# A change to a kernel

A Trainium2 kernel in raw Bass. Each change is traced through the code before it is run; then its result is given, and at the end why.

## The inputs

From the reference program:

~~~python
kernel_name = 'mk_conv_seq_d2_conv_nchw128_9ff37a'
~~~

The reference program's inputs, by name, type and shape:

~~~text
x: float32 [16, 128, 56, 56]
L0_conv_pos_w: float32 [128, 1, 3, 3]
L0_conv_pos_b: float32 [128]
L0_conv_ln1_g: float32 [128]
L0_conv_ln1_b: float32 [128]
L0_conv_qkv_w: float32 [128, 384]
L0_conv_qkv_b: float32 [384]
L0_conv_lepe_w: float32 [128, 1, 5, 5]
L0_conv_lepe_b: float32 [128]
L0_conv_wo_w: float32 [128, 128]
L0_conv_wo_b: float32 [128]
L0_conv_ln2_g: float32 [128]
L0_conv_ln2_b: float32 [128]
L0_conv_mlp_w1: float32 [128, 384]
L0_conv_mlp_b1: float32 [384]
L0_conv_mlp_w2: float32 [384, 128]
L0_conv_mlp_b2: float32 [128]
L1_conv_conv_w: float32 [128, 128, 3, 3]
L1_conv_conv_b: float32 [128]
L1_conv_gn_w: float32 [128]
L1_conv_gn_b: float32 [128]
L1_conv_in_proj_w: float32 [64, 16]
L1_conv_conv1d_w: float32 [32, 1, 4]
L1_conv_conv1d_b: float32 [32]
L1_conv_x_proj_w: float32 [33, 32]
L1_conv_dt_proj_w: float32 [32, 1]
L1_conv_dt_proj_b: float32 [32]
L1_conv_A_log: float32 [32, 16]
L1_conv_D: float32 [32]
L1_conv_out_proj_w: float32 [16, 32]
~~~

## The kernel

This version passes the check below. Parts that the changes do not touch are left out, as marked.

~~~python
from contextlib import ExitStack
import concourse.bass as bass
from concourse import mybir
FP32 = mybir.dt.float32
BF16 = mybir.dt.bfloat16
U32 = mybir.dt.uint32
ALU = mybir.AluOpType
ACT = mybir.ActivationFunctionType
AXX = mybir.AxisListType.X
IMGS, C, H, W = 16, 128, 56, 56
PIX = H * W
NWIN, WS = 7, 8
WPIX = WS * WS
P2 = NWIN * NWIN
STRIP = WS * W
HEADS, HD, TOPK = 4, 32, 4
SCALE = float(C) ** -0.5
MLP = 3
POS_TAPS, LEPE_TAPS = 9, 25
T, K, DI, NS, G = 8, 16, 32, 16, 4
# ... lines 21 to 23 left out
ONE = 1
TOK = T * C
HALF = NS // 2
NB = IMGS // G
EPS_LN, EPS_GN = 1e-6, 1e-5
_V = {}
def _columns():
    at = 0
    for name, n in (("pos_w", 9), ("pos_b", 1), ("g1", 1), ("b1", 1), ("qkv_b", 3), ("lepe_w", 25), ("lepe_b", 1),
                    ("wo_b", 1), ("g2", 1), ("b2", 1), ("mb1", 3), ("mb2", 1), ("conv_b", 1), ("gn_w", 1), ("gn_b", 1),
                    ("c1b", 1), ("dtb", 1), ("D", 1), ("alog", NS), ("headmask", 4), ("rowmask", 2)):
        _V[name] = (at, n)
        at += n
    return at
NV = _columns()
def layer0(nc, d, x3_dram, ys_dram):
    ctx = ExitStack()
    with ctx:
        def sb(name, shape, dt=FP32):
            return ctx.enter_context(nc.sbuf_tensor(name, shape, dt))
        sems = []
# ... lines 45 to 62 stand in the diff
        xpad = sb("xpad", [C, H + 2, W + 2])
        x1 = sb("x1", [C, H, W])
        qs = sb("qs", [C, P2, WPIX])
        ks = sb("ks", [C, P2 * WPIX])
# ... lines 67 to 74 stand in the diff
        lnv = sb("lnv", [C, STRIP])
        rstd = sb("rstd", [C, 2, STRIP])
        xn = sb("xn", [C, 2, NWIN, WPIX])
        xw = sb("xw", [C, P2])
        qw = sb("qw", [C, 2, P2])
        lg = sb("lg", [P2, P2])
# ... lines 81 to 103 stand in the diff
        s_cen = sem("s_cen")
        s_sq = sem("s_sq")
        s_var = sem("s_var")
# ... lines 107 to 111 left out
        s_qk = sem("s_qk")
        s_v = sem("s_v")
        s_xw = sem("s_xw")
        s_qw = sem("s_qw")
        s_qwe = sem("s_qwe")
# ... lines 117 to 124 stand in the diff
        s_ri = sem("s_ri")
# ... lines 126 to 137 stand in the diff
        s_h = sem("s_h")
        s_g = sem("s_g")
        s_y2 = sem("s_y2")
# ... lines 141 to 145 left out
        s_x3o = sem("s_x3o")
        s_yso = sem("s_yso")
        def v(name, i=0, n=1, rows=slice(None)):
# ... lines 149 to 172 stand in the diff
            sp.dma_start(wconv[:, :, :], d["conv_w"]).then_inc(s_w, 16)
            sp.wait_ge(s_zero, ONE + 1)
            def load(image):
                sp.dma_start(xpad[:, 1:H + 1, 1:W + 1],
                             d["x"][bass.ds(image, 1)].rearrange("a c h w -> c (a h) w")).then_inc(s_x, 16)
            load(0)
            with sp.Fori(0, NB) as bq:
                with sp.Fori(0, G) as bg:
                    b = bq * G + bg
                    sp.wait_ge(s_top, ONE + 3 * (b + 1))
                    sp.dma_start(ixrow[0:1, :].rearrange("a (p k) -> a p k", k=TOPK), ix8[:, 0:TOPK]
                                 ).then_inc(s_ix, 16)
# ... lines 185 to 204 stand in the diff
            sp.wait_ge(s_x3o, ONE + 16 * IMGS)
            sp.wait_ge(s_x, ONE + 16 * (IMGS + 1))
        @block.gpsimd
        def _(pool):
            for x in sems:
                pool.sem_inc(x, ONE)
            nc.gpsimd.memset(vpad[:, :, :], 0.0)
            nc.gpsimd.memset(ysb[:, :], 0.0)
# ... lines 213 to 259 stand in the diff
            act.wait_ge(s_w, ONE + 16 * N_W)
            act.wait_ge(s_fold, ONE + 1)
            for j in range(3):
                nc.scalar.activation(fb[:, j:j + 1], bank[0][:, j:j + 1], ACT.Identity, bias=v("qkv_b", j))
            for j in range(3):
# ... lines 265 to 270 stand in the diff
                nc.scalar.activation(sq[:, s % 2], bank[s % 2][:, 0:STRIP], ACT.Square).then_inc(s_sq, 1)
                act.wait_ge(s_var, ONE + n)
                nc.scalar.activation(lnv[:, :], bank[2][:, 0:STRIP], ACT.Ln, bias=epsc[:, 0:1]).then_inc(s_ln, 1)
                act.wait_ge(s_ln, ONE + n)
# ... lines 275 to 298 stand in the diff
                    act.preload_act_table_set("natural_log_exp_and_others")
                    norm(b, 0, 0)
                    for s in range(SN):
                        if s + 1 < SN:
# ... lines 303 to 309 stand in the diff
                    act.wait_ge(s_qw, ONE + 2 * b + 2)
# ... lines 311 to 334 stand in the diff
                        act.wait_ge(s_x3, ONE + b * SN + s + 1)
                        nc.scalar.activation(x3pad[:, 1 + WS * s:1 + WS * (s + 1), 1:W + 1],
                                             x1[:, WS * s:WS * (s + 1), :], ACT.Copy).then_inc(s_pad, 1)
                    for s in range(SN):
                        for j in range(MLP):
# ... lines 340 to 342 left out
                            nc.scalar.activation(hid[:, s % 2, j], bank[3 + j][:, 0:STRIP], ACT.Gelu,
                                                 bias=fb[:, 3 + j:4 + j]).then_inc(s_g, 1)
# ... lines 345 to 349 left out
                    for s in range(SN):
                        act.wait_ge(s_cv, ONE + b * SN + s + 1)
                        p = bank[s % 2]
                        at = s * STRIP
# ... lines 354 to 356 left out
                        if n < STRIP:
                            nc.scalar.activation(ysb[up, 0:WPIX], p[lo, n:STRIP], ACT.Identity,
                                                 bias=v("conv_b", rows=lo))
                        nc.scalar.activation(ysb[up, WPIX + at:WPIX + at + STRIP], p[up, 0:STRIP], ACT.Identity,
                                             bias=v("conv_b", rows=up)).then_inc(s_ys, 1)
                    act.wait_ge(s_ys, ONE + SN * (b + 1))
                    act.dma_start(ys_dram[bass.ds(bq, 1), :, :, bass.ds(bg, 1), :].rearrange("q j c g p -> c (q j g) p"),
# ... lines 364 to 366 left out
        def _(dve):
            dve.wait_ge(s_w, ONE + 16 * N_W)
            dve.wait_ge(s_fold, ONE + 1)
            nc.vector.tensor_scalar(out=wqkv[:, :], in0=wqkv[:, :], scalar1=v("g1"), scalar2=None, op0=ALU.mult)
            nc.vector.tensor_scalar(out=w1[:, :], in0=w1[:, :], scalar1=v("g2"), scalar2=None, op0=ALU.mult)
            nc.vector.tensor_scalar(out=wc1[:, :], in0=v("pos_w", 4), scalar1=1.0, scalar2=None, op0=ALU.add
                                    ).then_inc(s_prep, 1)
# ... lines 374 to 422 stand in the diff
                    dve.wait_ge(s_x, ONE + 16 * (b + 1))
                    dve.wait_ge(s_x3o, ONE + 16 * b)
                    dve.wait_ge(s_pad, ONE + SN * b)
                    nc.vector.tensor_scalar(out=x1[:, :, :], in0=xpad[:, 1:H + 1, 1:W + 1], scalar1=wc1[:, 0:1],
                                            scalar2=v("pos_b"), op0=ALU.mult, op1=ALU.add).then_inc(s_pos, 1)
                    n = 1
                    for k, (dy, dx) in enumerate(PTAPS):
                        if (dy, dx) == (0, 0):
                            continue
                        dve.wait_ge(s_pos, ONE + b * POS_TAPS + n)
                        nc.vector.scalar_tensor_tensor(
                            out=x1[:, :, :], in0=xpad[:, 1 + dy:1 + dy + H, 1 + dx:1 + dx + W],
                            scalar=v("pos_w", k), in1=x1[:, :, :], op0=ALU.mult, op1=ALU.add).then_inc(s_pos, 1)
# ... lines 436 to 438 left out
                    def normalise(s):
# ... lines 440 to 442 left out
                        nc.vector.tensor_tensor(out=xn[:, s % 2].rearrange("c w (y x) -> c w y x", y=WS),
                                                in0=by_window(bank[s % 2][:, 0:STRIP]), in1=by_window(rstd[:, s % 2]),
                                                op=ALU.mult).then_inc(s_xn, 1)
                    normalise(0)
                    for s in range(SN):
# ... lines 448 to 450 left out
                        nc.vector.tensor_reduce(out=xw[:, NWIN * s:NWIN * (s + 1)], in_=xn[:, s % 2], axis=AXX,
                                                op=ALU.add).then_inc(s_xw, 1)
                        dve.wait_ge(s_q, ONE + b * 3 * SN + 3 * s + 3)
                        nc.vector.tensor_scalar(
                            out=vpad[:, 2 + WS * s:2 + WS * (s + 1), 2:2 + W].rearrange("c y (w x) -> c w y x", x=WS),
                            in0=bank[5][:, 0:STRIP].rearrange("c (w y x) -> c w y x", w=NWIN, y=WS),
                            scalar1=fb[:, 2:3], scalar2=None, op0=ALU.add).then_inc(s_v, 1)
                        for j, (w0, w1_) in enumerate(((0, 4), (4, 7))):
                            dve.wait_ge(s_vt, ONE + b * 2 * SN + 2 * s + j + 1)
                            nc.vector.tensor_copy(vt[:, (NWIN * s + w0) * C:(NWIN * s + w1_) * C],
                                                  bank[6 + j][0:WPIX, 0:(w1_ - w0) * C]).then_inc(s_v, 1)
                    dve.wait_ge(s_lg, ONE + b + 1)
                    nc.vector.tensor_copy(lg[:, :], bank[0][0:P2, 128:128 + P2]).then_inc(s_top, 1)
                    dve.wait_ge(s_top, ONE + 3 * b + 1)
                    dve.sem_inc(s_gate, 1)
                    nc.vector.max(out=mx8[:, :], in_=lg[:, :]).then_inc(s_top, 1)
                    dve.wait_ge(s_top, ONE + 3 * b + 2)
                    dve.wait_ge(s_ix, ONE + 16 * b)
# ... lines 469 to 489 stand in the diff
                        nc.vector.scalar_tensor_tensor(out=xs, in0=bank[6 + s % 2][:, 0:STRIP], scalar=v("wo_b"),
                                                       in1=xs, op0=ALU.add, op1=ALU.add).then_inc(s_x2, 1)
                    residual(0)
                    residual(1)
                    for s in range(SN):
# ... lines 495 to 497 left out
                        nc.vector.tensor_tensor(out=xn2[:, NWIN * s:NWIN * (s + 1), :].rearrange("c w k -> c (w k)"),
                                                in0=bank[s % 2][:, 0:STRIP], in1=rstd[:, s % 2], op=ALU.mult
                                                ).then_inc(s_xn2, 1)
                    for s in range(SN):
# ... lines 502 to 504 left out
                        nc.vector.scalar_tensor_tensor(out=xs, in0=bank[6 + s % 2][:, 0:STRIP], scalar=v("mb2"),
                                                       in1=xs, op0=ALU.add, op1=ALU.add).then_inc(s_x3, 1)
        @block.tensor
        def _(pe):
            pe.wait_ge(s_w, ONE + 16 * N_W)
# ... lines 510 to 514 left out
            pe.wait_ge(s_fb, ONE + 1)
# ... lines 516 to 518 left out
            with pe.Fori(0, NB) as bq:
                with pe.Fori(0, G) as bg:
# ... lines 521 to 540 left out
                    for s in range(SN):
# ... lines 542 to 545 left out
                        for j in range(3):
                            if s == 0:
                                pe.wait_ge(s_g, ONE + b * MLP * SN)
                            elif j < 2:
                                pe.wait_ge(s_qk, ONE + b * 2 * SN + 2 * (s - 1) + j + 1)
                            else:
                                pe.wait_ge(s_v, ONE + b * 3 * SN + 3 * (s - 1) + 1)
# ... lines 553 to 556 left out
                        for j, (w0, w1_) in enumerate(((0, 4), (4, 7))):
                            if s == 0:
                                pe.wait_ge(s_x3, ONE + b * SN)
                            else:
                                pe.wait_ge(s_v, ONE + b * 3 * SN + 3 * (s - 1) + 2 + j)
                            for w in range(w0, w1_):
                                m = nc.tensor.matmul(bank[6 + j][0:WPIX, (w - w0) * C:(w - w0 + 1) * C],
# ... lines 564 to 566 left out
                    for j in range(2):
                        nc.tensor.matmul(bank[0][:, 64 * j:64 * j + P2], wqkv[:, j * C:(j + 1) * C], xw[:, :],
                                         start=True, stop=True).then_inc(s_qw, 1)
# ... lines 570 to 638 stand in the diff
                    for s in range(SN):
                        if s + 2 < SN:
# ... lines 641 to 672 left out
def sequences(nc, d, ys_dram, xr_dram):
    ctx = ExitStack()
    with ctx:
        def sb(name, shape, dt=FP32):
            return ctx.enter_context(nc.sbuf_tensor("b_" + name, shape, dt))
        sems = []
        def sem(name):
            sems.append(ctx.enter_context(nc.semaphore("b_" + name)))
            return sems[-1]
# ... lines 682 to 687 left out
        vec = sb("vec", [C, NV])
        ident = sb("ident", [C, C])
# ... lines 690 to 705 left out
        sp_ = sb("sp", [C, TOK])
# ... lines 707 to 720 left out
        s_w = sem("w")
# ... lines 722 to 744 left out
        s_use = sem("use")
# ... lines 746 to 752 left out
        s_o = sem("o")
        s_oe = sem("oe")
        s_os = sem("os")
        def v(name, i=0, n=1):
            at = _V[name][0] + i
            return vec[:, at:at + n]
        N_W = 10
# ... lines 760 to 762 left out
        DIRECT = (0, 2, 4)
        SLOTS = (("p", 0), ("p", 1), ("p", 2), ("b", 0), ("b", 1), ("b", 2), ("b", 3), ("b", 4), ("p", 3), ("b", 5),
# ... lines 765 to 800 left out
        def _(sp):
            for dst, src in ((vec, "vecs"), (ident, "ident"), (wx, "wx"), (wz, "wz"), (wdt, "xp_dt"), (dtw, "dt_w"),
                             (wbc, "xp_bc"), (wout, "w_out"), (pickf, "pick")):
                sp.dma_start(dst[:, :], d[src]).then_inc(s_w, 16)
            sp.dma_start(wtap[:, :, :], d["taps"]).then_inc(s_w, 16)
            def load(n):
                sp.dma_start(yc[:, :, :], ys_dram[bass.ds(n, 1)].rearrange("a c g p -> c (a g) p")).then_inc(s_yc, 16)
# ... lines 808 to 834 left out
        def _(pool):
            for x in reversed(sems):
                pool.sem_inc(x, ONE)
            def products(n, h):
# ... lines 839 to 841 left out
                for q, i in enumerate(POOLED):
                    pool.wait_ge(s_ce, copied(n, h, q))
                    now = hh[:, half, i, :]
# ... lines 845 to 853 left out
        def _(act):
# ... lines 855 to 867 left out
            def turned(n):
                act.wait_ge(s_t, ONE + n + 1)
                nc.scalar.activation(yT[:, :, :].rearrange("c q m -> c (q m)"), misc[0][:, :], ACT.Copy).then_inc(s_te, 1)
            def copy_c(n, h, q):
                slot = SLOTS.index(("p", q))
# ... lines 873 to 892 left out
            def part(n, h, dst, ready, done):
# ... lines 894 to 915 left out
            def decay(n, h, states):
# ... lines 917 to 920 left out
                for i in states:
                    nc.scalar.activation(dA[:, h, i, :], dt[:, C:TOK], ACT.Exp,
                                         scale=negA[:, HALF * h + i:HALF * h + i + 1]).then_inc(s_a, 1)
# ... lines 924 to 944 left out
            def body(n, par):
                first, more = is_first(n), before_end(n, 1)
# ... lines 947 to 989 left out
        def _(dve):
# ... lines 991 to 1015 left out
            def states_in(n, h, i):
                slot = SLOTS.index(("b", i))
# ... lines 1018 to 1022 left out
            def states_out(n, h, q):
                slot = SLOTS.index(("d", q))
                now = hh[:, 1 - h, DIRECT[q], :]
                dve.wait_ge(s_rep, made(n, h, slot))
                nc.vector.tensor_tensor(out=now, in0=rep[slot % 2][:, :], in1=now, op=ALU.mult).then_inc(s_use, 1)
            def recur(n, h, between):
                dve.wait_ge(s_a, ONE + NS * n + HALF * (h + 1))
                dve.wait_ge(s_use, all_b(n, h))
                for j in range(STEPS):
# ... lines 1032 to 1034 left out
                    now = hh[:, h, :, C * t:C * (t + 1)]
# ... lines 1036 to 1069 left out
        def _(pe):
# ... lines 1071 to 1073 left out
            def turn(n):
# ... lines 1075 to 1117 left out
            def repeat(n, par, h, s):
# ... lines 1119 to 1130 left out
                if prior:
                    at, was = (n, h), prior[-1]
                elif is_first(n) and h == 0:
                    at = None
                else:
                    at = (n, 0) if h == 1 else (n - 1, 1)
# ... lines 1137 to 1154 left out
            def add(n, h, i):
# ... lines 1156 to 1186 left out
            def body(n, par):
                first, more = is_first(n), before_end(n, 1)
# ... lines 1189 to 1248 left out
def normalise(nc, d, x3_dram, xr_dram, out):
    ctx = ExitStack()
    with ctx:
        def sb(name, shape, dt=FP32):
            return ctx.enter_context(nc.sbuf_tensor("c_" + name, shape, dt))
        sems = []
        def sem(name):
            sems.append(ctx.enter_context(nc.semaphore("c_" + name)))
            return sems[-1]
        red = [ctx.enter_context(nc.psum_tensor(f"c_red{i}", [C, 2], FP32)) for i in range(2)]
        S = 2
        vec = sb("vec", [C, NV])
# ... lines 1261 to 1272 left out
        s_gate = sem("gate")
        s_w = sem("w")
# ... lines 1275 to 1277 left out
        s_m = sem("m")
# ... lines 1279 to 1283 left out
        def v(name):
            return vec[:, _V[name][0]:_V[name][0] + 1]
        N_W, LOADS, STATS = 2, 6, 9
# ... lines 1287 to 1409 left out
    vecs = np.concatenate([cols[n] for n in _V], axis=1)
    w_in = a[L1 + "in_proj_w"]
    wx, wz = np.zeros((2, G, K, G, DI), f32), np.zeros((2, G, K, G, DI), f32)
    taps = np.zeros((5, 2, G, K, G, DI), f32)
# ... lines 1414 to 1436 left out
    rows = np.arange(C) % 64 // 16
# ... lines 1438 to 1457 left out
~~~

## The check

Each version is built for the chip and then run in the instruction-level simulator with its race detector on. The run must end, and the outputs must be finite and agree with the reference within bounds. A version can fail by a data race, a semaphore race, a deadlock, NaN or inf, wrong values, a read of memory that it has not written, or a refusal by the build. The simulator fills memory that was never written with NaN and refuses most reads of bytes that still belong to an earlier tile.

## Change 1, to the kernel above

~~~diff
--- before.py
+++ after.py
@@ -45,18 +45,23 @@
         def sem(name):
             sems.append(ctx.enter_context(nc.semaphore(name)))
             return sems[-1]
-        bank = [ctx.enter_context(nc.psum_tensor(f"bank{i}", [C, 512], FP32)) for i in range(8)]
+        score = ctx.enter_context(nc.psum_tensor("score", [C, HEADS, 2, TOPK * WPIX], FP32))
+        turn = ctx.enter_context(nc.psum_tensor("turn", [C, 2 * HEADS, C], FP32))
+        upper = [ctx.enter_context(nc.psum_tensor(f"upper{i}", [C, 512], FP32)) for i in range(2)]
+        bank = [score[:, i].rearrange("c u k -> c (u k)") for i in range(HEADS)]
+        bank += [turn[:, HEADS * i:HEADS * (i + 1)].rearrange("c j m -> c (j m)") for i in range(2)]
+        bank += [x[:, :] for x in upper]
         vec = sb("vec", [C, NV])
         ident = sb("ident", [C, C])
         centre = sb("centre", [C, C])
         mean = sb("mean", [C, C])
-        fold = sb("fold", [C, WPIX])
         wqkv = sb("wqkv", [C, 3 * C])
         wo = sb("wo", [C, C])
         w1 = sb("w1", [C, MLP * C])
         w2 = sb("w2", [C, MLP, C])
         wconv = sb("wconv", [C, 9, C])
         fb = sb("fb", [C, 6])
+        fbq = sb("fbq", [C, 1])
         obias = sb("obias", [C, 1])
         epsc = sb("epsc", [C, 1])
         wc1 = sb("wc1", [C, 1])
@@ -67,8 +72,7 @@
         vt = sb("vt", [WPIX, P2 * C])
         vpad = sb("vpad", [C, H + 4, W + 4])
         oacc = sb("oacc", [C, H, W])
-        att = sb("att", [C, P2, WPIX])
-        xn2 = att
+        xn2 = sb("xn2", [C, P2, WPIX])
         x3pad = sb("x3pad", [C, H + 2, W + 2])
         ysb = sb("ysb", [C, SPX])
         sq = sb("sq", [C, 2, STRIP])
@@ -81,23 +85,19 @@
         mx8 = sb("mx8", [P2, 8])
         ix8 = sb("ix8", [P2, 8], U32)
         ixrow = sb("ixrow", [1, P2 * TOPK], U32)
-        qbd = sb("qbd", [C, 2, 4, WPIX])
-        nmax = sb("nmax", [C, 2, 2])
-        prob = sb("prob", [C, 2, 2, 256])
-        psums = sb("psums", [C, 2, 2])
-        rinv = sb("rinv", [C, 2, 2])
-        rmask = sb("rmask", [C, 2, 2, 2])
-        VSLOTS = 4
-        ksel = sb("ksel", [C, 2, TOPK * WPIX])
-        vsel = sb("vsel", [2 * WPIX, VSLOTS, TOPK // 2, C])
-        pT = sb("pT", [2 * WPIX, 2, 4, C])
-        on = sb("on", [C, 2, C])
+        nmax = sb("nmax", [C, 2, HEADS])
+        prob = sb("prob", [C, 2, HEADS, TOPK * WPIX])
+        psums = sb("psums", [C, 2, HEADS])
+        rinv = sb("rinv", [C, 2, HEADS])
+        SLOTS = 3
+        ksel = sb("ksel", [C, SLOTS, 2, TOPK * WPIX])
+        vsel = sb("vsel", [2 * WPIX, SLOTS, 2, TOPK // 2, C])
+        pT = sb("pT", [2 * WPIX, 2, 2 * HEADS, C])
         hid = sb("hid", [C, 2, MLP, STRIP])
         s_gate = sem("s_gate")
         s_w = sem("s_w")
         s_prep = sem("s_prep")
         s_fb = sem("s_fb")
-        s_oz = sem("s_oz")
         s_fold = sem("s_fold")
         s_x = sem("s_x")
         s_pos = sem("s_pos")
@@ -117,8 +117,8 @@
         s_lg = sem("s_lg")
         s_top = sem("s_top")
         s_ix = sem("s_ix")
-        s_bd = sem("s_bd")
-        s_vs = [sem(f"s_vs{i}") for i in range(4)]
+        s_ks = [sem(f"s_ks{i}") for i in range(SLOTS)]
+        s_vs = [sem(f"s_vs{i}") for i in range(SLOTS)]
         s_s = sem("s_s")
         s_m = sem("s_m")
         s_p = sem("s_p")
@@ -126,12 +126,9 @@
         s_pt = sem("s_pt")
         s_pte = sem("s_pte")
         s_o = sem("s_o")
-        s_on = sem("s_on")
-        s_of = sem("s_of")
+        s_nm = sem("s_nm")
         s_oa = sem("s_oa")
         s_lepe = sem("s_lepe")
-        s_lm = sem("s_lm")
-        s_la = sem("s_la")
         s_wo = sem("s_wo")
         s_x2 = sem("s_x2")
         s_xn2 = sem("s_xn2")
@@ -149,24 +146,24 @@
             at = _V[name][0] + i
             return vec[rows, at:at + n]
         SN = NWIN
-        NW = P2
-        LQ = 3
-        LROWS = H // (LQ + 1)
-        LEPES = LEPE_TAPS * LQ
-        LEAD, BODY = 5, 8
-        TAP_MUL, TAP_ADD = (0, 1, 2, 4, 5), (2, 3, 5, 6, 7)
+        PAIRS = (P2 + 1) // 2
+        def wins(p):
+            return min(2, P2 - 2 * p)
+        def rows(p):
+            return slice(0, WPIX * wins(p))
+        def gathered(b, p):
+            same = range(p % SLOTS, PAIRS, SLOTS)
+            return ONE + 16 * TOPK * (b * sum(wins(x) for x in same) + sum(wins(x) for x in same if x <= p))
         PTAPS = [(k // 3 - 1, k % 3 - 1) for k in range(POS_TAPS)]
-        N_W = 10
-        def chosen(engine, w, windows=1):
+        N_W = 9
+        def chosen(w, windows):
             return nc.values_load_multi_w_load_instructions(
-                ixrow[0:1, bass.ds(w * TOPK, TOPK * windows)], engines=[engine], min_val=0, max_val=P2 - 1,
+                ixrow[0:1, bass.ds(w * TOPK, TOPK * windows)], engines=[mybir.EngineType.SP], min_val=0, max_val=P2 - 1,
                 skip_runtime_bounds_check_because="max_index gives places among a row's P2 scores")[1]
-        def product(dx):
-            return hid[:, dx % 2].rearrange("c j p -> c (j p)")[:, 0:LROWS * W].rearrange("c (y x) -> c y x", x=W)
         block = ctx.enter_context(nc.Block())
         @block.sync
         def _(sp):
-            for dst, src in ((vec, "vecs"), (ident, "ident"), (centre, "centre"), (mean, "mean"), (fold, "fold"),
+            for dst, src in ((vec, "vecs"), (ident, "ident"), (centre, "centre"), (mean, "mean"),
                              (wqkv, "qkv_w"), (wo, "wo_w"), (w1, "mlp_w1")):
                 sp.dma_start(dst[:, :], d[src]).then_inc(s_w, 16)
             sp.dma_start(w2[:, :, :], d["mlp_w2"].rearrange("(j p) n -> p j n", p=C)).then_inc(s_w, 16)
@@ -185,20 +182,33 @@
                     sp.wait_ge(s_pos, ONE + (b + 1) * POS_TAPS)
                     load((b + 1) % IMGS)
                     sp.wait_ge(s_ix, ONE + 16 * (b + 1))
+                    sp.wait_ge(s_qk, ONE + 2 * SN * (b + 1))
                     sp.wait_ge(s_v, ONE + 3 * SN * (b + 1))
                     sp.sem_inc(s_gate, 1)
-                    def gather(w, u, at, first=False):
-                        sp.wait_ge(s_o, ONE + b * NW if first else ONE + b * NW + w - (VSLOTS - 1))
-                        for t in range(TOPK):
-                            sp.dma_start(vsel[WPIX * (t % 2):WPIX * (t % 2 + 1), u, t // 2, :],
-                                         vt[:, bass.ds(at[t] * C, C)]).then_inc(s_vs[u], 16)
-                    at = chosen(mybir.EngineType.SP, 0, LEAD)
-                    for w in range(LEAD):
-                        gather(w, w % VSLOTS, at[w * TOPK:(w + 1) * TOPK], w < VSLOTS)
-                    with sp.Fori(0, (NW - LEAD) // VSLOTS) as k:
-                        at = chosen(mybir.EngineType.SP, k * VSLOTS + LEAD, VSLOTS)
-                        for i in range(VSLOTS):
-                            gather(k * VSLOTS + i + LEAD, (LEAD + i) % VSLOTS, at[i * TOPK:(i + 1) * TOPK])
+                    def gather(slot, at):
+                        for j in range(len(at) // TOPK):
+                            for t in range(TOPK):
+                                w = at[j * TOPK + t]
+                                sp.dma_start(ksel[:, slot, j, WPIX * t:WPIX * (t + 1)],
+                                             ks[:, bass.ds(w * WPIX, WPIX)]).then_inc(s_ks[slot], 16)
+                        for j in range(len(at) // TOPK):
+                            for t in range(TOPK):
+                                w = at[j * TOPK + t]
+                                sp.dma_start(vsel[WPIX * (t % 2):WPIX * (t % 2 + 1), slot, j, t // 2, :],
+                                             vt[:, bass.ds(w * C, C)]).then_inc(s_vs[slot], 16)
+                    per = 2 * TOPK
+                    sp.wait_ge(s_o, ONE + PAIRS * b)
+                    at = chosen(0, 2 * SLOTS)
+                    for i in range(SLOTS):
+                        gather(i, at[per * i:per * (i + 1)])
+                    with sp.Fori(0, (PAIRS - 1) // SLOTS - 1) as k:
+                        at = chosen((k + 1) * 2 * SLOTS, 2 * SLOTS)
+                        for i in range(SLOTS):
+                            sp.wait_ge(s_o, ONE + b * PAIRS + k * SLOTS + i + 1)
+                            gather(i, at[per * i:per * (i + 1)])
+                    sp.wait_ge(s_o, ONE + b * PAIRS + PAIRS - SLOTS)
+                    sp.sem_inc(s_gate, 1)
+                    gather((PAIRS - 1) % SLOTS, chosen(P2 - 1, 1))
                     sp.wait_ge(s_x3, ONE + SN * (b + 1))
                     sp.dma_start(x3_dram[bass.ds(b, 1)].rearrange("a c p -> c (a p)"),
                                  x1[:, :, :].rearrange("c h w -> c (h w)")).then_inc(s_x3o, 16)
@@ -213,47 +223,6 @@
             nc.gpsimd.memset(epsc[:, :], EPS_LN)
             nc.gpsimd.memset(x3pad[:, :, :], 0.0)
             nc.gpsimd.memset(xpad[:, :, :], 0.0).then_inc(s_zero, 1)
-            pool.wait_ge(s_w, ONE + 16 * N_W)
-            def query_block(b, w, u, first):
-                at = chosen(mybir.EngineType.Pool, w)
-                if not first:
-                    pool.wait_ge(s_s, ONE + b * NW + w - 1)
-                nc.gpsimd.tensor_tensor(
-                    out=qbd[:, u], in0=qs[:, bass.ds(w, 1), :].broadcast_to([C, 4, WPIX]),
-                    in1=v("headmask", 0, 4).unsqueeze(2).broadcast_to([C, 4, WPIX]),
-                    op=ALU.mult).then_inc(s_bd, 1)
-                for t in range(TOPK):
-                    m = nc.gpsimd.tensor_copy(ksel[:, u, WPIX * t:WPIX * (t + 1)], ks[:, bass.ds(at[t] * WPIX, WPIX)])
-                m.then_inc(s_bd, 1)
-            with pool.Fori(0, NB) as bq:
-                with pool.Fori(0, G) as bg:
-                    b = bq * G + bg
-                    pool.wait_ge(s_lepe, ONE + LQ + b * LEPES)
-                    pool.wait_ge(s_wo, ONE + b * SN)
-                    pool.wait_ge(s_la, ONE + b * LEPE_TAPS)
-                    pool.sem_inc(s_gate, 1)
-                    nc.gpsimd.memset(oacc[:, :, :], 0.0).then_inc(s_oz, 1)
-                    pool.wait_ge(s_qk, ONE + 2 * SN * (b + 1))
-                    pool.wait_ge(s_ix, ONE + 16 * (b + 1))
-                    pool.sem_inc(s_gate, 1)
-                    def tap_add(dy, dx):
-                        tap = b * LEPE_TAPS + dy * 5 + dx
-                        pool.wait_ge(s_lm, ONE + tap + 1)
-                        pool.wait_ge(s_la, ONE + tap)
-                        dst = oacc[:, LQ * LROWS:H, :]
-                        nc.gpsimd.tensor_tensor(out=dst, in0=product(dx), in1=dst, op=ALU.add).then_inc(s_la, 1)
-                    for w in range(LEAD):
-                        query_block(b, w, w % 2, w < 2)
-                    pool.wait_ge(s_oz, ONE + b + 1)
-                    pool.sem_inc(s_gate, 1)
-                    with pool.Fori(0, 5) as dy:
-                        for i in range(BODY):
-                            query_block(b, dy * BODY + i + LEAD, (LEAD + i) % 2, False)
-                            if i in TAP_ADD:
-                                tap_add(dy, TAP_ADD.index(i))
-                    with pool.Fori(0, (NW - LEAD - 5 * BODY) // 2) as k:
-                        for i in range(2):
-                            query_block(b, k * 2 + i + LEAD + 5 * BODY, (LEAD + i) % 2, False)
         @block.scalar
         def _(act):
             act.wait_ge(s_zero, ONE + 1)
@@ -265,6 +234,8 @@
                 m = nc.scalar.activation(fb[:, 3 + j:4 + j], bank[0][:, 3 + j:4 + j], ACT.Identity, bias=v("mb1", j))
             m.then_inc(s_fb, 1)
             act.wait_ge(s_fb, ONE + 1)
+            nc.scalar.activation(fbq[:, :], fb[:, 0:1], ACT.Copy, scale=SCALE).then_inc(s_fb, 1)
+            act.wait_ge(s_fb, ONE + 2)
             def norm(b, s, second):
                 n = b * 2 * SN + s + SN * second + 1
                 act.wait_ge(s_cen, ONE + n)
@@ -275,24 +246,21 @@
                 if s >= 2:
                     act.wait_ge(s_xn2 if second else s_xn, b * SN + s - 1)
                 nc.scalar.activation(rstd[:, s % 2], lnv[:, :], ACT.Exp, scale=-0.5).then_inc(s_rs, 1)
-            def window(b, w, par, i=None):
-                n = b * NW + w
-                u = (par + 1) % 2
-                if i is None or 1 <= i <= NW:
-                    act.wait_ge(s_pt, ONE + n)
-                    if i is None or i >= 3:
-                        act.wait_ge(s_o, ONE + n - 2)
-                    nc.scalar.activation(pT[:, u].rearrange("k i m -> k (i m)"), bank[2 + u][:, :], ACT.Identity
-                                         ).then_inc(s_pte, 1)
-                if i is None or i < NW:
-                    u = par
-                    act.wait_ge(s_m, ONE + n + 1)
-                    if i is None or i >= 2:
-                        act.wait_ge(s_ri, ONE + 2 * n - 2)
-                    for hp in range(2):
-                        nc.scalar.activation(prob[:, u, hp], bank[u][:, 256 * hp:256 * hp + 256], ACT.Exp,
-                                             bias=nmax[:, u, hp:hp + 1], accum_out=psums[:, u, hp:hp + 1]
-                                             ).then_inc(s_p, 1)
+            def weights(b, p):
+                n, u = b * PAIRS + p, p % 2
+                act.wait_ge(s_m, ONE + n + 1)
+                if p >= 2:
+                    act.wait_ge(s_pt, ONE + n - 1)
+                for h in range(HEADS):
+                    nc.scalar.activation(prob[rows(p), u, h], score[rows(p), h, u], ACT.Exp,
+                                         bias=nmax[rows(p), u, h:h + 1], accum_out=psums[rows(p), u, h:h + 1]
+                                         ).then_inc(s_p, 1)
+            def turned(b, p):
+                n, u = b * PAIRS + p, p % 2
+                act.wait_ge(s_pt, ONE + n + 1)
+                if p >= 2:
+                    act.wait_ge(s_o, ONE + n - 1)
+                nc.scalar.activation(pT[:, u, :, rows(p)], turn[:, :, rows(p)], ACT.Copy).then_inc(s_pte, 1)
             with act.Fori(0, NB) as bq:
                 with act.Fori(0, G) as bg:
                     b = bq * G + bg
@@ -303,7 +271,8 @@
                             norm(b, s + 1, 0)
                         act.wait_ge(s_q, ONE + b * 3 * SN + 3 * s + 1)
                         nc.scalar.activation(qs[:, NWIN * s:NWIN * (s + 1), :].rearrange("c w k -> c (w k)"),
-                                             bank[3][:, 0:STRIP], ACT.Identity, bias=fb[:, 0:1]).then_inc(s_qk, 1)
+                                             bank[3][:, 0:STRIP], ACT.Identity, bias=fbq[:, 0:1], scale=SCALE
+                                             ).then_inc(s_qk, 1)
                         act.wait_ge(s_q, ONE + b * 3 * SN + 3 * s + 2)
                         nc.scalar.activation(ks[:, STRIP * s:STRIP * (s + 1)], bank[4][:, 0:STRIP],
                                              ACT.Identity, bias=fb[:, 1:2]).then_inc(s_qk, 1)
@@ -311,24 +280,11 @@
                     for j in range(2):
                         nc.scalar.activation(qw[:, j], bank[0][:, j * 64:j * 64 + P2], ACT.Identity,
                                              bias=fb[:, j:j + 1], scale=1.0 / WPIX).then_inc(s_qwe, 1)
-                    for w in range(LEAD):
-                        window(b, w, w % 2, w)
-                    def tap_multiply(dy, dx):
-                        tap = b * LEPE_TAPS + dy * 5 + dx
-                        act.wait_ge(s_la, ONE + tap if dx == 0 else ONE + tap - 1)
-                        act.sem_inc(s_gate, 1)
-                        nc.scalar.activation(product(dx), vpad[:, bass.ds(dy + LQ * LROWS, LROWS), dx:dx + W], ACT.Copy,
-                                             scale=vec[:, bass.ds(dy * 5 + dx + _V["lepe_w"][0], 1)]).then_inc(s_lm, 1)
-                    act.wait_ge(s_v, ONE + 3 * SN * (b + 1))
-                    with act.Fori(0, 5) as dy:
-                        for i in range(BODY):
-                            window(b, dy * BODY + i + LEAD, (LEAD + i) % 2)
-                            if i in TAP_MUL:
-                                tap_multiply(dy, TAP_MUL.index(i))
-                    with act.Fori(0, (NW - LEAD - 5 * BODY) // 2) as k:
-                        for i in range(2):
-                            window(b, k * 2 + i + LEAD + 5 * BODY, (LEAD + i) % 2)
-                    window(b, NW, NW % 2, NW)
+                    for p in range(PAIRS + 1):
+                        if p < PAIRS:
+                            weights(b, p)
+                        if p >= 1:
+                            turned(b, p - 1)
                     for s in range(SN):
                         norm(b, s, 1)
                     def pad(s):
@@ -374,49 +330,43 @@
             dve.wait_ge(s_fb, ONE + 1)
             nc.vector.tensor_tensor(out=obias[:, :], in0=fb[:, 2:3], in1=v("lepe_b"), op=ALU.add).then_inc(s_prep, 1)
             dve.wait_ge(s_prep, ONE + 2)
-            dve.sem_inc(s_lepe, LQ)
-            def lepe(b, dy, dx, part):
-                src = vpad[:, bass.ds(dy + part * LROWS, LROWS), dx:dx + W]
-                dst = oacc[:, part * LROWS:(part + 1) * LROWS, :]
-                dve.wait_ge(s_lepe, ONE + b * LEPES + (dy * 5 + dx) * LQ + part + 1)
-                nc.vector.scalar_tensor_tensor(out=dst, in0=src, scalar=vec[:, bass.ds(dy * 5 + dx + _V["lepe_w"][0], 1)],
-                                               in1=dst, op0=ALU.mult, op1=ALU.add).then_inc(s_lepe, 1)
-            def window(b, w, par, i=None, extra=()):
-                n = b * NW + w
-                if i is None or i < NW:
-                    u = par
-                    dve.wait_ge(s_s, ONE + n + 1)
-                    if i is None or i >= 2:
-                        dve.wait_ge(s_p, ONE + 2 * n - 2)
-                    nc.vector.tensor_reduce(out=nmax[:, u], in_=bank[u][:, :].rearrange("c (h k) -> c h k", h=2),
-                                            axis=AXX, op=ALU.max, negate=True).then_inc(s_m, 1)
-                for f in extra:
-                    f()
-                if i is None or 1 <= i <= NW:
-                    u = (par + 1) % 2
-                    dve.wait_ge(s_p, ONE + 2 * n)
-                    nc.vector.reciprocal(rinv[:, u], psums[:, u]).then_inc(s_ri, 1)
-                    dve.wait_ge(s_ri, ONE + 2 * n - 1)
-                    nc.vector.tensor_tensor(out=rmask[:, u], in0=rinv[:, u].unsqueeze(2).broadcast_to([C, 2, 2]),
-                                            in1=v("rowmask", 0, 2).unsqueeze(1).broadcast_to([C, 2, 2]),
-                                            op=ALU.mult).then_inc(s_ri, 1)
-                if i is None or 2 <= i <= NW + 1:
-                    u = par
-                    dve.wait_ge(s_ri, ONE + 2 * n - 2)
-                    dve.wait_ge(s_o, ONE + n - 1)
-                    if i is None or i >= 4:
-                        dve.wait_ge(s_of, ONE + n - 3)
-                    nc.vector.tensor_tensor(
-                        out=on[:, u].rearrange("c (a k) -> c a k", k=HD),
-                        in0=bank[4 + u][:, 0:C].rearrange("c (a k) -> c a k", k=HD),
-                        in1=rmask[:, u].rearrange("c a k -> c (a k)").unsqueeze(2).broadcast_to([C, 4, HD]),
-                        op=ALU.mult).then_inc(s_on, 1)
-                if i is None or 4 <= i <= NW + 3:
-                    u = par
-                    dve.wait_ge(s_of, ONE + n - 3)
-                    nc.vector.tensor_scalar(out=att[:, bass.ds(w - 4, 1), :].rearrange("c a k -> c (a k)"),
-                                            in0=bank[6 + u][:, 0:WPIX], scalar1=obias[:, 0:1], scalar2=None,
-                                            op0=ALU.add).then_inc(s_oa, 1)
+            def largest(b, p):
+                n, u = b * PAIRS + p, p % 2
+                dve.wait_ge(s_s, ONE + n + 1)
+                nc.vector.tensor_reduce(out=nmax[rows(p), u], in_=score[rows(p), :, u], axis=AXX, op=ALU.max,
+                                        negate=True).then_inc(s_m, 1)
+            def share(b, p):
+                n, u = b * PAIRS + p, p % 2
+                dve.wait_ge(s_p, ONE + HEADS * (n + 1))
+                nc.vector.reciprocal(rinv[rows(p), u], psums[rows(p), u]).then_inc(s_ri, 1)
+                dve.wait_ge(s_ri, ONE + n + 1)
+                for h in range(HEADS):
+                    now = prob[rows(p), u, h]
+                    m = nc.vector.tensor_scalar(out=now, in0=now, scalar1=rinv[rows(p), u, h:h + 1], scalar2=None,
+                                                op0=ALU.mult)
+                m.then_inc(s_nm, 1)
+            def lepe(b, k):
+                src = vpad[:, k // 5:k // 5 + H, k % 5:k % 5 + W]
+                if k == 0:
+                    dve.wait_ge(s_wo, ONE + b * SN)
+                    nc.vector.tensor_scalar(out=oacc[:, :, :], in0=src, scalar1=v("lepe_w"), scalar2=obias[:, 0:1],
+                                            op0=ALU.mult, op1=ALU.add).then_inc(s_lepe, 1)
+                else:
+                    dve.wait_ge(s_lepe, ONE + b * LEPE_TAPS + k)
+                    dve.wait_ge(s_oa, ONE + b * SN + merged(k))
+                    nc.vector.scalar_tensor_tensor(out=oacc[:, :, :], in0=src, scalar=v("lepe_w", k), in1=oacc[:, :, :],
+                                                   op0=ALU.mult, op1=ALU.add).then_inc(s_lepe, 1)
+            LAG = 3
+            def ended(r):
+                return (NWIN * r + NWIN - 1) // 2
+            def merged(k):
+                return len([r for r in range(SN) if ended(r) + LAG <= k])
+            def merge(b, r, taps):
+                dve.wait_ge(s_o, ONE + b * PAIRS + ended(r) + 1)
+                dve.wait_ge(s_lepe, ONE + b * LEPE_TAPS + taps)
+                dst = oacc[:, WS * r:WS * (r + 1), :].rearrange("c y (w x) -> c w y x", x=WS)
+                nc.vector.tensor_tensor(out=dst, in0=bank[6 + r % 2][:, 0:STRIP].rearrange(
+                    "c (w y x) -> c w y x", w=NWIN, y=WS), in1=dst, op=ALU.add).then_inc(s_oa, 1)
             with dve.Fori(0, NB) as bq:
                 with dve.Fori(0, G) as bg:
                     b = bq * G + bg
@@ -469,21 +419,16 @@
                     dve.sem_inc(s_gate, 1)
                     nc.vector.max_index(out=ix8[:, :], in_max=mx8[:, :], in_values=lg[:, :]).then_inc(s_top, 1)
                     dve.wait_ge(s_v, ONE + 3 * SN * (b + 1))
-                    dve.wait_ge(s_oz, ONE + b + 1)
-                    for w in range(LEAD):
-                        window(b, w, w % 2, w)
-                    with dve.Fori(0, 5) as dy:
-                        taps = [(lambda dx=dx, part=part: lepe(b, dy, dx, part)) for dx in range(5)
-                                for part in range(LQ)]
-                        per = len(taps) / BODY
-                        for i in range(BODY):
-                            window(b, dy * BODY + i + LEAD, (LEAD + i) % 2,
-                                   extra=taps[round(i * per):round((i + 1) * per)])
-                    with dve.Fori(0, (NW - LEAD - 5 * BODY) // 2) as k:
-                        for i in range(2):
-                            window(b, k * 2 + i + LEAD + 5 * BODY, (LEAD + i) % 2)
-                    for w in range(NW, NW + 4):
-                        window(b, w, w % 2, w)
+                    for p in range(PAIRS + LAG):
+                        if 1 <= p <= PAIRS:
+                            share(b, p - 1)
+                        if p < PAIRS:
+                            largest(b, p)
+                        for r in range(SN):
+                            if ended(r) + LAG == p:
+                                merge(b, r, min(p, LEPE_TAPS))
+                        if p < LEPE_TAPS:
+                            lepe(b, p)
                     def residual(s):
                         dve.wait_ge(s_wo, ONE + b * SN + s + 1)
                         xs = x1[:, WS * s:WS * (s + 1), :].rearrange("c y x -> c (y x)")
@@ -570,69 +515,60 @@
                     pe.wait_ge(s_qwe, ONE + 2 * b + 2)
                     nc.tensor.matmul(bank[0][0:P2, 128:128 + P2], qw[:, 0], qw[:, 1], start=True, stop=True
                                      ).then_inc(s_lg, 1)
-                    def window(w, par, slot, at, i=None):
-                        n = b * NW + w
-                        if i is None or 4 <= i <= NW + 3:
-                            u = par
-                            pe.wait_ge(s_on, ONE + n - 3)
-                            if i is None or i >= 6:
-                                pe.wait_ge(s_oa, ONE + n - 5)
-                            nc.tensor.matmul(bank[6 + u][:, 0:WPIX], on[:, u], fold[:, :], start=True, stop=True
-                                             ).then_inc(s_of, 1)
-                        if i is None or i < NW:
-                            u = par
-                            pe.wait_ge(s_bd, ONE + 2 * n + 2)
-                            if i is None or i >= 2:
-                                pe.wait_ge(s_p, ONE + 2 * n - 2)
-                            for hp in range(2):
-                                m = nc.tensor.matmul(bank[u][:, 256 * hp:256 * hp + 256],
-                                                     qbd[:, u, 2 * hp:2 * hp + 2].rearrange("c h k -> c (h k)"),
-                                                     ksel[:, u, :], start=True, stop=True)
-                            m.then_inc(s_s, 1)
-                        if i is None or 2 <= i <= NW + 1:
-                            u = par
-                            pe.wait_ge(s_pte, ONE + n - 1)
-                            pe.wait_ge(s_vs[slot], ONE + 16 * TOPK * (b * len(range(slot, NW, VSLOTS)) + at))
-                            if i is None or i >= 4:
-                                pe.wait_ge(s_on, ONE + n - 3)
-                            for hp in range(2):
-                                for c in range(2):
-                                    m = nc.tensor.matmul(bank[4 + u][:, 64 * hp:64 * hp + 64], pT[:, u, 2 * hp + c],
-                                                         vsel[:, slot, c, 64 * hp:64 * hp + 64],
+                    def scores(p):
+                        n, u, slot = b * PAIRS + p, p % 2, p % SLOTS
+                        pe.wait_ge(s_ks[slot], gathered(b, p))
+                        if p >= 2:
+                            pe.wait_ge(s_p, ONE + HEADS * (n - 1))
+                        for j in range(wins(p)):
+                            for h in range(HEADS):
+                                head = slice(HD * h, HD * (h + 1))
+                                m = nc.tensor.matmul(score[WPIX * j:WPIX * (j + 1), h, u], qs[head, 2 * p + j, :],
+                                                     ksel[head, slot, j, :], start=True, stop=True)
+                        m.then_inc(s_s, 1)
+                    def transposes(p):
+                        n, u = b * PAIRS + p, p % 2
+                        pe.wait_ge(s_nm, ONE + n + 1)
+                        if p >= 1:
+                            pe.wait_ge(s_pte, ONE + n)
+                        for h in range(HEADS):
+                            for c in range(2):
+                                m = nc.tensor.transpose(turn[:, 2 * h + c, rows(p)], prob[rows(p), u, h, C * c:C * (c + 1)],
+                                                        ident[rows(p), rows(p)])
+                        m.then_inc(s_pt, 1)
+                    def attend(p):
+                        n, u, slot = b * PAIRS + p, p % 2, p % SLOTS
+                        pe.wait_ge(s_pte, ONE + n + 1)
+                        pe.wait_ge(s_vs[slot], gathered(b, p))
+                        for j in range(wins(p)):
+                            r, w = divmod(2 * p + j, NWIN)
+                            if w == 0 and r >= 2:
+                                pe.wait_ge(s_oa, ONE + b * SN + r - 1)
+                            for c in range(2):
+                                for h in range(HEADS):
+                                    head = slice(HD * h, HD * (h + 1))
+                                    m = nc.tensor.matmul(bank[6 + r % 2][head, WPIX * w:WPIX * (w + 1)],
+                                                         vsel[:, slot, j, c, head],
+                                                         pT[:, u, 2 * h + c, WPIX * j:WPIX * (j + 1)],
                                                          start=(c == 0), stop=(c == 1))
-                            m.then_inc(s_o, 1)
-                        if i is None or 1 <= i <= NW:
-                            u = (par + 1) % 2
-                            pe.wait_ge(s_p, ONE + 2 * n)
-                            if i is None or i >= 3:
-                                pe.wait_ge(s_pte, ONE + n - 2)
-                            for hp in range(2):
-                                for c in range(2):
-                                    m = nc.tensor.transpose(bank[2 + u][:, C * (2 * hp + c):C * (2 * hp + c + 1)],
-                                                            prob[:, u, hp, C * c:C * (c + 1)], ident[:, :])
-                            m.then_inc(s_pt, 1)
+                        m.then_inc(s_o, 1)
                     pe.wait_ge(s_qk, ONE + 2 * SN * (b + 1))
                     pe.wait_ge(s_v, ONE + 3 * SN * (b + 1))
                     pe.sem_inc(s_gate, 1)
-                    for w in range(LEAD):
-                        window(w, w % 2, (w - 2) % VSLOTS, (w - 2) // VSLOTS + 1, w)
-                    with pe.Fori(0, (NW - LEAD) // VSLOTS) as k:
-                        for i in range(VSLOTS):
-                            w = LEAD + i - 2
-                            window(k * VSLOTS + i + LEAD, (LEAD + i) % 2, w % VSLOTS, k + w // VSLOTS + 1)
-                    for w in range(NW, NW + 4):
-                        window(w, w % 2, (w - 2) % VSLOTS, (w - 2) // VSLOTS + 1, w)
+                    for p in range(PAIRS + 2):
+                        if p < PAIRS:
+                            scores(p)
+                        if 1 <= p <= PAIRS:
+                            transposes(p - 1)
+                        if p >= 2:
+                            attend(p - 2)
                     def project(s):
                         if s >= 2:
                             pe.wait_ge(s_x2, ONE + b * SN + s - 1)
                         nc.tensor.matmul(bank[6 + s % 2][:, 0:STRIP], wo[:, :], strip_of(oacc, s),
-                                         start=True, stop=False)
-                        nc.tensor.matmul(bank[6 + s % 2][:, 0:STRIP], wo[:, :],
-                                         att[:, NWIN * s:NWIN * (s + 1), :].rearrange("c w (y x) -> c y w x", y=WS),
-                                         start=False, stop=True).then_inc(s_wo, 1)
-                    pe.wait_ge(s_oa, ONE + NW * (b + 1))
-                    pe.wait_ge(s_lepe, ONE + LQ + LEPES * (b + 1))
-                    pe.wait_ge(s_la, ONE + LEPE_TAPS * (b + 1))
+                                         start=True, stop=True).then_inc(s_wo, 1)
+                    pe.wait_ge(s_oa, ONE + SN * (b + 1))
+                    pe.wait_ge(s_lepe, ONE + LEPE_TAPS * (b + 1))
                     project(0)
                     project(1)
                     cen(0, 1)
~~~

### Trace

1. Hunks in order.
- PSUM: eight `bank{i}` become `score` [C,4,2,256] fp32 (8192 B, four banks), `turn` [C,8,128] (4096 B, two banks) and two `upper`. `bank` becomes a list of views. `fold` goes, `fbq` comes.
- `att` goes; `xn2` gets its own memory.
- `qbd`, `rmask`, `on` go; `prob`, `ksel`, `vsel`, `pT` and the statistics are reshaped; `SLOTS = 3`.
- `s_oz`, `s_bd`, `s_on`, `s_of`, `s_lm`, `s_la` go; `s_ks[3]`, `s_vs[3]`, `s_nm` come.
- Helpers `wins`, `rows`, `gathered`; `N_W = 9`.
- SP gathers `ksel` and `vsel`. Pool's loop goes.
- ACT: `fbq`, `weights`, `turned`, scaled `qs`.
- DVE: `largest`, `share`, `lepe`, `merge`.
- PE: `scores`, `transposes`, `attend`, one-matmul `project`.

2. PSUM layout. One head of `score` is 2·256·4 = 2048 B, so head h fills bank h, and both parities u lie inside that one bank. `turn` packs four 512 B slots per bank. The total is 8 banks, which fits exactly.

3. SBUF, bytes per partition. xpad 13456, x1/qs/ks 37632, vt 25088, vpad 14400, oacc and xn2 25088, x3pad 13456 make 129120. sq, lnv, rstd, xn add 12544, hid 10752, and vec with the weights 11568: 163984. prob 8192, pT 8192, ksel 6144, vsel 6144 bring 192656; small tensors about 1770. `ysb` is `[C, SPX]` with SPX left out; its printed indices reach 64 + 3136 = 3200 columns, 12800 B. About 207200 B against about 208 KiB. The known part fits by about 5.7 KB; SPX itself cannot be confirmed.

4. Loads: seven in the tuple, then `w2` and `wconv`: nine, equal to `N_W`. `fbq` is written after `act.wait_ge(s_fb, ONE + 1)` and waited for at `ONE + 2`; other waiters ask for `ONE + 1`, which still means `fb` is done.

5. SP slots. PAIRS = 25. The prologue gathers pairs 0..2; `Fori(0, 7)` gathers 3..23; the tail gathers pair 24 into slot 0. For k=0, i=0 the wait is `s_o >= ONE + 25b + 1`: pair 0 has left slot 0. For k=6, i=2 it is 25b+21, so pair 20 has left slot 2. The tail waits for 22, so pair 21 has left slot 0. Slot 0 receives 8·2+1 = 17 windows per image, the sum in `gathered`. Does another gather's early increments satisfy a wait? Refill of a slot follows `attend`, which itself waited for the full `s_vs`, after `scores` waited for the full `s_ks`; so no two fills of one slot are in flight together.

6. New sources. `ks` is ready by the added `s_qk` wait and `vt` by `s_v`. PE turns to the next image's Q/K only after consuming these gathers, so neither buffer is overwritten early. `chosen` loads 24 values at a time; the Trainium skill does not say how many registers SP has.

7. Operands of `scores`: `qs[head]` is [32,64], `ksel[head]` is [32,256], output [64,256] at partitions 64j. Row tile h always goes to bank h, so different row tiles never write one bank. `transposes` gives [128, rows]. `attend` takes K=128 and writes [32,64] to `bank[6 + r % 2]`; key 128c+p is choice t=2c+p//64, matching `vsel`'s placement. The c=0 start and c=1 accumulation concern one quadrant with only one group open.

8. SBUF reuse. `prob[u]` at p=2 is rewritten after `s_pt >= ONE+n-1`, hence after transposes(0). `psums[u]` was read before that, since `s_nm` precedes `s_pt`. `nmax[u]` is rewritten after share(p-1) saw exp p-1 complete. `pT[u]` waits for attend(p-2). `rinv` is guarded by `s_ri`. These close.

9. Accumulation in `oacc`. `ended(0)` = 3, so merge 0 comes at p=6, waits for four `s_o` and six `s_lepe`; lepe(6) then waits for one `s_oa`. The last, `ended(6)` = 24, comes at p=27, inside `range(28)`, with taps 25. PE's pair 7 starts r=2 on bank 6 and waits for merge(0). `project` waits for all seven merges and all 25 taps.

10. Can the loops lock? In trip p PE runs scores(p), transposes(p-1), attend(p-2). DVE's share(p-1) needs exp(p-1), then largest(p) needs scores(p), which PE issues before transposes(p-1). ACT's turned(p-1) needs those transposes. SP's refill for p needs attend(p-3), in PE's trip p-1. No cycle appears.

11. Now the two parities in one bank. Readers: `largest` takes `score[rows(p), :, u]`, and `weights` takes `score[rows(p), h, u]`. The writer is `matmul(score[WPIX*j:..., h, u]...)`, waiting for `s_ks` and, from p=2, `s_p >= ONE + HEADS*(n-1)`. Does this keep the writer off a bank in use? At p=1 there is only `s_ks[1]`. After scores(0), `s_s` releases largest(0), which reads columns 0..255 of banks 0..3, then four Exps; scores(1) writes columns 256..511 of the same banks and the same partitions, with no wait on either.

12. A middle trip, b=0, p=10. The wait `s_p >= ONE + 36` covers Exps of pairs 0..8. PE comes from transposes(8), released by share(8), and attend(7). After share(8) DVE goes to largest(9), a 1024-element read of parity 1, and ACT follows with four Exps of pair 9. scores(10) writes parity 0 of those four banks. No printed wait names largest(9) or Exp 9. At p=24 the wait is 4·23 = 92, covering pairs 0..22, so pair 23 is again unprotected.

13. Bytes are disjoint, but does that suffice? The Trainium skill, on the PSUM page, says that two engines on the same bank and quadrant at once collide even at disjoint columns, and that guarding goes by bank × quadrant. The replaced lines used `bank[u]`, a bank for each parity, which kept this pairing apart.

14. Other banks. `turn` is rewritten only after `s_pte` for p-1. Banks 6 and 7 alternate with r and wait for `s_oa`. Neither has the parity problem.

15. Weighing: addressing, counts, buffer reuse and progress hold. The first fault met is scores(1) against largest(0) or weights(0), recurring every trip: a PSUM bank conflict without an ordering edge. What remains uncertain is whether the detector reports disjoint columns. The forecast is a data race of the bank-conflict kind.

Verdict before the run: it fails with a data race (chance of passing: 37 in 100).

### Result

The version failed with a data race.

~~~text
PsumBankConflict: PSUM bank conflict (core 0): PE WRITE(score) and the earlier Activation READ(score) both use PSUM bank 0, partitions 0-31, and nothing orders them: the earlier instruction is Activation instruction #45 and engine PE is only synchronized with Activation instructions through #44.
Prior Instruction I-1240 : ACT Activation wait:S[s_m]>=R[Activation_tmp_1237] out=[dt.float32@prob_set:[[2048, 128], [1, 256]], dt.float32@psums_set:[[8, 128], [1, 1]]] in=[dt.float32@score_set:[[2048, 128], [1, 256]], dt.float32@nmax_set:[[8, 128], [1, 1]], 1, 0] func=ActivationFunctionType.Exp  update:S[s_p]++1
Current Instruction I-2786 :  PE Matmult wait:S[s_ks1]>=R[PE_tmp_2783] out=[dt.float32@score_set+256:[[2048, 64], [1, 256]]] in=[dt.float32@ksel_set+512:[[1536, 32], [1, 256]], dt.float32@qs_set+128:[[3136, 32], [1, 64]]] start_tensor_calc=True stop_tensor_calc=True tile_size=(32, 64) tile_position=(0, 0) 
~~~

## Trying a fix

Step 11 found it. `score_set+256`, `qs_set+128` and `s_ks1` mark scores(1), head 0; Activation #45 is pair 0's Exp reading bank 0. PE is synchronized only through #44. Every scores(p) must wait for pair p-1's four Exps; separating parities instead would put two row tiles in one bank.

~~~diff
--- before.py
+++ after.py
@@ -519,6 +519,6 @@
                         n, u, slot = b * PAIRS + p, p % 2, p % SLOTS
                         pe.wait_ge(s_ks[slot], gathered(b, p))
-                        if p >= 2:
-                            pe.wait_ge(s_p, ONE + HEADS * (n - 1))
+                        if p >= 1:
+                            pe.wait_ge(s_p, ONE + HEADS * n)
                         for j in range(wins(p)):
                             for h in range(HEADS):
~~~

The count `HEADS * n` covers all Exps through pair p-1, and each followed largest(p-1) through `s_m`, so both readers leave the banks before scores(p). Exp(p-1) needs only scores(p-1), largest(p-1) and transposes(p-3), all earlier in PE's order, so no cycle arises. No memory is added. The main risk is a later fault hidden by this early stop, perhaps in the new gathers or merges. Chance of passing: 83 in 100.

The patched version passed the check.

The run confirms that the longer wait clears the check; the patched version was not run on a chip. The patch cures the fault and gives up the overlap of `scores(p)` with pair p-1's readers. Before the first write to bank h, a wait for that head's Exp of pair p-1 alone would also order that bank's accesses; this was not run. "Every scores(p)" holds from p=1. The forecast's "only" is false: ACT runs `turned(p-3)` first, so Exp(p-1) also follows attend(p-5). That too is earlier in PE's order.

## Why change 1 failed

The rule that decides the case is the one in the Trainium skill's PSUM page: two engines are kept apart by bank and quadrant, not by address. In the earlier kernel `bank[u]` gave each parity its own bank, so a wait for the Exps of the same parity was enough.

A chip would be harmed when the accesses overlap: the PSUM page reports `PSUM_COLLISION` and wrong reads at disjoint columns too. Overlap here on a chip: not run.

The trace in hindsight. The forecast was right, by the true cause. Steps 11 to 13 decided it, and they hold: the missing wait at p=1, its return in later trips, and the rule by bank and quadrant. Of the two readers that step 15 left open, the message picks `weights(0)`.

The result settles step 15's doubt: the checker does report disjoint columns of one bank. Step 3 left SPX open and step 6 the number of SP registers; the build got past both. Step 10's order of trips still leads to no deadlock in the patched version, which passed with the longer wait. On `rinv` in step 8: `s_ri` orders its read after its write, and its reuse is ordered through `s_nm`, `s_pt` and `s_p` too.

To carry over. When double buffers for two engines move into halves of one PSUM tile, divide the byte offsets by 2048: if both halves fall in one bank and the accesses share a quadrant of 32 partitions, the writer and the other half's readers must be ordered as well.
